# A change to a kernel

A Trainium2 kernel in raw Bass. Each change is traced through the code before it is run; then its result is given, and at the end why.

## The inputs

The reference program's inputs, by name, type and shape:

~~~text
x: float32 [4, 512, 512]
ctx_2048: float32 [4, 1024, 512]
mask_BxS2_bf1: bool [4, 1024]
L0_attn_wq_comp: float32 [512, 128]
L0_attn_wq_up: float32 [128, 2048]
L0_attn_wk: float32 [512, 128]
L0_attn_wv: float32 [512, 128]
L0_attn_q_norm_w: float32 [128]
L0_attn_k_norm_w: float32 [128]
L0_attn_sink_logit: float32 [16]
L0_attn_out_w1: float32 [4, 512, 512]
L0_attn_out_w2: float32 [2048, 512]
L0_xattn_Wq: float32 [512, 512]
L0_xattn_Wk: float32 [512, 128]
L0_xattn_Wv: float32 [512, 128]
L0_xattn_Wo: float32 [512, 512]
L0_ffn_w_gate: float32 [2048, 512]
L0_ffn_w_up: float32 [2048, 512]
L0_ffn_w_down: float32 [512, 2048]
~~~

## The kernel

This version passes the check below. Parts that the changes do not touch are left out, as marked.

~~~python
import concourse.bass as bass
from concourse import mybir
from contextlib import ExitStack
F32 = mybir.dt.float32
F32R = mybir.dt.float32r
BF16 = mybir.dt.bfloat16
U8 = mybir.dt.uint8
ALU = mybir.AluOpType
ACT = mybir.ActivationFunctionType
AXX = mybir.AxisListType.X
P = 128
B, T, D = 4, 512, 512
DC = D // P
TILES = B * T // P
TPB = T // P
H1 = 16
G1 = 4
GROUPS = H1 // G1
STEPS = TILES * GROUPS
SPB = TPB * GROUPS
ROT = 64
EPS_RMS = 1e-6
EPS_LN = 1e-5
QSCALE = 32 ** -0.5
F = 2048
FFN_CHUNKS = 24
MAGIC = 1.5 * 2.0 ** 23
EPS_Q = 1e-5
BIG = 1e30
def clear_semaphores(nc, sems):
    nums = sorted(s.num for s in sems)
    first = 0
    for k in range(1, len(nums) + 1):
        if k == len(nums) or nums[k] != nums[k - 1] + 1:
            nc.gpsimd.sem_clear(range(nums[first], nums[k - 1] + 1))
            first = k
class CrossFetch:
    def __init__(self, nc, stack, shared, ctx_t, wq, wk, wv):
        def sem(name):
            return stack.enter_context(nc.semaphore("x_" + name))
# ... lines 41 to 50 left out
    def early(self, sp):
        ctx_t, wq, wk, wv = self.sources
        sp.dma_start(self.wk, wk.rearrange("(c p) n -> p c n", p=P)).then_inc(self.wk_in, 16)
        for j in range(2):
            sp.dma_start(self.ctxT[:, j], ctx_t[0, :, j * 512:(j + 1) * 512].rearrange("(c p) n -> p c n", p=P)).then_inc(self.ctx_in[j], 16)
        sp.dma_start(self.wq, wq.rearrange("(c p) n -> p c n", p=P)).then_inc(self.wq_in, 16)
        sp.dma_start(self.wv, wv.rearrange("(c p) n -> p c n", p=P)).then_inc(self.wv_in, 16)
    def late(self, sp, x1_rows):
        for i in range(TPB):
            sp.dma_start(self.xt[:, i, :], x1_rows[i * P:(i + 1) * P, :]).then_inc(self.x1_in[i], 16)
def decoder_layer(nc, ins, out):
    x1 = nc.dram_tensor("x1_scratch", [B * T, D], F32, kind="Internal").ap()
    x2 = nc.dram_tensor("x2_scratch", [B * T, D], F32, kind="Internal").ap()
    ffn_quant = nc.dram_tensor("ffn_quant", [3, P, 8192], BF16, kind="Internal").ap()
    ffn_total = nc.dram_tensor("ffn_total", [3, P], F32, kind="Internal").ap()
    with ExitStack() as stack:
        shared = stack.enter_context(nc.sbuf_tensor("shared", [P, 9216], F32))
        ident = stack.enter_context(nc.sbuf_tensor("ident", [P, P], F32))
        ident_bf = stack.enter_context(nc.sbuf_tensor("ident_bf", [P, P], BF16))
        rows = stack.enter_context(nc.sbuf_tensor("rows", [P, 3, D], F32))
        x1_stored = [stack.enter_context(nc.semaphore(f"x1_stored{j}")) for j in range(2)]
        x2_stored = [stack.enter_context(nc.semaphore(f"x2_stored{j}")) for j in range(3)]
        w_mean = stack.enter_context(nc.sbuf_tensor("w_mean", [P, 3], F32))
        fetch = CrossFetch(nc, stack, shared, ins["ctx_2048"], ins["L0_xattn_Wq"], ins["L0_xattn_Wk"], ins["L0_xattn_Wv"])
        ffn_x = [shared[:, 8192 + j * D:8192 + (j + 1) * D] for j in range(2)]
        ffn_x_in = [stack.enter_context(nc.semaphore(f"ffn_x_in{j}")) for j in range(2)]
        ffn_in = [stack.enter_context(nc.semaphore(f"ffn_in{m}")) for m in range(3)]
# ... lines 78 to 87 left out
def phase_self_attention(nc, x_rows, x1_rows, wq_comp, wq_up, wk, wv, q_norm_w, k_norm_w, sink,
                         w1t, w2, c_rope, c_window, c_ident, shared, w_mean, ident, ident_bf, rows, x1_stored, ffn_w, ffn_quant, ffn_total, fetch):
    with ExitStack() as stack:
        def sb(name, shape, dt=F32):
            return stack.enter_context(nc.sbuf_tensor("a_" + name, shape, dt))
        def ps(name, shape=(P, 512)):
            return stack.enter_context(nc.psum_tensor("a_" + name, list(shape), F32))
        sems = []
        def sem(name):
            sems.append(stack.enter_context(nc.semaphore("a_" + name)))
            return sems[-1]
# ... lines 99 to 160 left out
        row_sum = sb("row_sum", [P, 2, G1])
        den = sb("den", [P, 2, G1])
        inv_den = sb("inv_den", [P, 2, G1])
        pT_hi = sb("pT_hi", [P, 2, G1 * P], F32R)
# ... lines 165 to 193 left out
        scores_made, s_max_ready, neg_max_ready = sem("scores_made"), sem("s_max_ready"), sem("neg_max_ready")
        sink_arg_ready, sink_exp_ready, exp_ready, den_ready, inv_ready, p_ready = (
            sem(n) for n in ("sink_arg_ready", "sink_exp_ready", "exp_ready", "den_ready", "inv_ready", "p_ready"))
        pT_made, pT_hi_ready, pT_lo_ready = sem("pT_made"), sem("pT_hi_ready"), sem("pT_lo_ready")
        a_made, aT_hi_ready, aT_lo_ready = sem("a_made"), sem("aT_hi_ready"), sem("aT_lo_ready")
# ... lines 199 to 206 left out
        CS = range(-9, STEPS + 3)
        def blocks(t):
            n4 = t % TPB
            return [n4 - 1, n4] if n4 else [n4]
        def tile_of(c, ahead):
            return (c + ahead) // 4 if (c + ahead) % 4 == 0 and 0 <= (c + ahead) // 4 < TILES else None
        def merged_heads(c):
            return range(4) if c == -8 else range(2 * (c + 9), 2 * (c + 9) + 2) if -8 < c < -1 else []
        def merge_bank(m):
            return (ps_s[:, 0:2, :], ps_s[:, 2:4, :], ps_pT[:, 0:1, :], ps_pT[:, 1:2, :])[m % 4].rearrange("p a n -> p (a n)")
# ... lines 217 to 221 left out
        def ffn_source(k):
            w, m = ffn_w[k // 8], k % 8
            if k // 8 < 2:
                return w[m // 2 * P:(m // 2 + 1) * P, m % 2 * 1024:(m % 2 + 1) * 1024]
            return w[2 * m * P:(2 * m + 2) * P, :].rearrange("(c p) n -> p c n", p=P)
        def chunk_view(buf, k):
            return buf.rearrange("p (c n) -> p c n", c=2) if k // 8 == 2 else buf
        def raw_part(m):
            at = rows[:, m - 5, :] if m >= 5 else work[:, m * 512:(m + 1) * 512]
            return at.rearrange("p (c n) -> p c n", c=DC)
# ... lines 232 to 235 left out
            def load_x(t):
                sp.dma_start(xt[:, t % XR1, :], x_rows[t * P:(t + 1) * P, :]).then_inc(x_in[t % XR1], 16)
            def load_merge(g):
                if g >= 2:
                    sp.wait_ge(w12_made, 4 * (g - 1))
                sp.dma_start(w1_raw[:, g % 2], w1t[g].rearrange("(c p) i -> p c i", p=P)).then_inc(w12_in[g % 2], 16)
                sp.dma_start(w2_raw[:, g % 2], w2[g * D:(g + 1) * D, :].rearrange("(c p) n -> p c n", p=P))\
                    .then_inc(w12_in[g % 2], 16)
# ... lines 244 to 258 left out
            def load_abs(k):
                if k == 0:
                    sp.wait_ge(w12_made, H1)
                if k >= 4:
                    sp.wait_ge(f_part_ready, k - 3)
                sp.dma_start(chunk_view(f_abs[:, k % 4, :], k), ffn_source(k)).then_inc(f_abs_in[k % 4], 16)
            def load_raw(k):
                if k >= 2:
                    sp.wait_ge(f_clip_ready, k - 1)
                sp.dma_start(chunk_view(f_raw[:, k % 2, :], k), ffn_source(k)).then_inc(f_raw_in[k % 2], 16)
            def store_quant(k):
                sp.wait_ge(f_quant_ready, k + 1)
                sp.dma_start(ffn_quant[k // 8, :, k % 8 * 1024:(k % 8 + 1) * 1024], f_quant[:, k % 2, :]).then_inc(f_stored[k % 2], 16)
            def store_sums(t):
                sp.wait_ge(f_sum_ready, t + 1)
                sp.dma_start(ffn_total[t:t + 1, :].rearrange("a p -> p a"), f_sum[:, t:t + 1]).then_inc(f_sum_out, 16)
            def load_sums(t):
                sp.wait_ge(f_sum_out, 16 * (t + 1))
                sp.dma_start(f_all[:, t, :], ffn_total[t:t + 1, :].broadcast_to([P, P])).then_inc(f_all_in, 16)
# ... lines 278 to 318 left out
            def split_part(m):
                act.wait_ge(part_in[m], 16)
                act.activation(parts[m][1], raw_part(m), ACT.Copy).then_inc(part_hi_ready, 1)
# ... lines 322 to 408 left out
        def _(dve):
# ... lines 410 to 415 left out
            def split_part(m):
                dve.wait_ge(part_hi_ready, m + 1)
                dve.tensor_tensor(out=parts[m][2], in0=raw_part(m), in1=parts[m][1].bitcast(F32), op=ALU.subtract)\
                    .then_inc(part_lo_ready, 1)
            for c in CS:
# ... lines 421 to 512 left out
                if 0 <= c < STEPS:
                    dve.wait_ge(den_ready, c + 1)
                    dve.reciprocal(inv_den[:, c % 2, :], den[:, c % 2, :]).then_inc(inv_ready, 1)
                if 0 <= c - 1 < STEPS:
                    k = c - 1
# ... lines 518 to 522 left out
        def _(pool):
            pool.wait_ge(const_ready, 4)
            pool.wait_ge(const_in, 96)
            def rotate(x, tmp, n4, heads, mul_ready, count, rope_ready):
                cos = rope[:, n4, 0:2, :].rearrange("p a c -> p (a c)").unsqueeze(1).to_broadcast([P, heads, ROT])
                nsin = rope[:, n4, 2:3, :].to_broadcast([P, heads, 32])
                psin = rope[:, n4, 3:4, :].to_broadcast([P, heads, 32])
                pool.tensor_tensor(out=tmp[:, :, 0, :], in0=x[:, :, 0:ROT], in1=cos, op=ALU.mult).then_inc(mul_ready, 1)
                pool.tensor_tensor(out=tmp[:, :, 1, 0:32], in0=x[:, :, 32:64], in1=nsin, op=ALU.mult).then_inc(mul_ready, 1)
                pool.tensor_tensor(out=tmp[:, :, 1, 32:64], in0=x[:, :, 0:32], in1=psin, op=ALU.mult).then_inc(mul_ready, 1)
                pool.wait_ge(mul_ready, count)
                pool.tensor_tensor(out=x[:, :, 0:ROT], in0=tmp[:, :, 0, :], in1=tmp[:, :, 1, :], op=ALU.add).then_inc(rope_ready, 1)
            for c in CS:
# ... lines 536 to 555 left out
                if 0 <= c < STEPS:
# ... lines 557 to 561 left out
                    pool.wait_ge(exp_ready, 4 * c + 4)
                    pool.tensor_tensor(out=den[:, c % 2, :], in0=row_sum[:, c % 2, :], in1=sink_exp[:, c % 2, :], op=ALU.add)\
                        .then_inc(den_ready, 1)
                    pool.wait_ge(inv_ready, c + 1)
                    pool.tensor_tensor(out=p[:, c % 2, :, 0:w], in0=p[:, c % 2, :, 0:w],
                                       in1=inv_den[:, c % 2, :].unsqueeze(2).to_broadcast([P, G1, w]), op=ALU.mult).then_inc(p_ready, 1)
# ... lines 568 to 573 left out
            def three(out_ap, hi, lo, rhs_hi, rhs_lo, start, stop):
                pe.matmul(out_ap, hi, rhs_hi, start=start, stop=False)
                pe.matmul(out_ap, hi, rhs_lo, start=False, stop=False)
                return pe.matmul(out_ap, lo, rhs_hi, start=False, stop=stop)
# ... lines 578 to 592 left out
            def queries_read(c):
                if 0 <= c + 1 < STEPS:
                    pe.wait_ge(qT_lo_ready, c + 2)
# ... lines 596 to 711 left out
HX, HPG, DH = 16, 4, 32
GX = HX // HPG
S = 1024
KB = S // P
MASKED = 2.0 ** 127
HEADS = B * HX
ROWS = 3 * DH
def phase_cross_attention(nc, x1_rows, x2_rows, ctx_t, mask, wo, c_slopes, c_slope_cols, c_key_rows, shared, ident, rows, x1_stored,
                          x2_stored, fetch, ffn_quant, ffn_in, ffn_x, ffn_x_in):
    with ExitStack() as stack:
        def sb(name, shape, dt=F32):
            return stack.enter_context(nc.sbuf_tensor("x_" + name, shape, dt))
        def ps(name, shape):
            return stack.enter_context(nc.psum_tensor("x_" + name, list(shape), F32))
        sems = []
        def sem(name):
            sems.append(stack.enter_context(nc.semaphore("x_" + name)))
            return sems[-1]
        half_neg = sb("half_neg", [P, TPB])
        slopes = sb("slopes", [P, HX])
        slope_cols = sb("slope_cols", [P, HX, 4])
        wq_sb, wk_sb, wv_sb, ctxT, xt = fetch.wq, fetch.wk, fetch.wv, fetch.ctxT, fetch.xt
        hT = sb("hT", [P, DC, T])
        wo_sb = sb("wo", [P, DC, D])
        mask_u8 = sb("mask_u8", [P, S], U8)
        mask_row = sb("mask_row", [P, 512])
        any_valid = sb("any_valid", [P, 2])
        stats = sb("stats", [P, TPB, 6])
        mv = sb("mv", [P, TPB, 2])
        ln_var = sb("ln_var", [P, TPB])
        ln_rstd = sb("ln_rstd", [P, TPB])
        ln_bias = sb("ln_bias", [P, TPB])
        q_hi = sb("q_hi", [P, T], F32R)
        q_lo = sb("q_lo", [P, T], F32R)
        k_hi = sb("k_hi", [P, S], F32R)
        k_lo = sb("k_lo", [P, S], F32R)
        Q = sb("Q", [P, HX, T], F32R)
        K = sb("K", [P, GX, S], F32R)
        V = sb("V", [P, 2, KB, GX, 3 * DH], F32R)
        maxes = sb("maxes", [P, 2, P])
        p = sb("p", [P, 3, 2, T])
        p_hi = sb("p_hi", [P, 4, 2, T], F32R)
        p_lo = sb("p_lo", [P, 3, 2, T], F32R)
        key_rows = p[:, 0:1, :, :].rearrange("p a j n -> p (a j n)")
        pv_lo = sb("pv_lo", [P, T])
        num = sb("num", [P, 2, T])
        den = sb("den", [P, 2, T])
        aT = sb("aT", [P, GX + 1, T])
        x1t = rows
        ps_a = ps("ps_a", (P, 2, 512))
        ps_b = ps("ps_b", (P, 2, 512))
        ps_o = [ps(f"ps_o{k}", (P, 512)) for k in range(2)]
        ps_j = ps("ps_j", (P, 512))
        ps_x = ps("ps_x", (P, 512))
        rows_in, cols_in = sem("rows_in"), sem("cols_in")
        wk_in, wv_in, wq_in, ctx_in, x1_in = fetch.wk_in, fetch.wv_in, fetch.wq_in, fetch.ctx_in, fetch.x1_in
        wo_in, mask_in = sem("wo_in"), sem("mask_in")
        res_in = [sem(f"res_in{j}") for j in range(3)]
        last_in, last_stored = sem("last_in"), sem("last_stored")
        q_spread = [sem(f"q_spread{g}") for g in range(GX)]
        k_spread = [sem(f"k_spread{g}") for g in range(GX)]
        ones_ready, half_ready, q_rows_ready, k_rows_ready, mask_ready, valid_ready = (
            sem(n) for n in ("ones_ready", "half_ready", "q_rows_ready", "k_rows_ready", "mask_ready", "valid_ready"))
        stats_ready, mv_ready, var_ready, rstd_ready, bias_ready, h_ready = (
            sem(n) for n in ("stats_ready", "mv_ready", "var_ready", "rstd_ready", "bias_ready", "h_ready"))
        first_k_made, first_k_hi_ready, first_k_lo_ready, first_norm_made, first_hT_ready, first_q_made, first_q_hi_ready, first_q_ready = (
            sem(n) for n in ("first_k_made", "first_k_hi_ready", "first_k_lo_ready", "first_norm_made", "first_hT_ready", "first_q_made",
                             "first_q_hi_ready", "first_q_ready"))
        first_heads_hi_ready, first_heads_dup_ready, first_heads_lo_ready = (
            sem(n) for n in ("first_heads_hi_ready", "first_heads_dup_ready", "first_heads_lo_ready"))
        job_made, job_hi_ready, job_read = sem("job_made"), sem("job_hi_ready"), sem("job_read")
        norm_made, norm_read = sem("norm_made"), sem("norm_read")
        a_ready, slope_ready, max_ready, max_made, max_row_ready = (
            sem(n) for n in ("a_ready", "slope_ready", "max_ready", "max_made", "max_row_ready"))
        b_ready, exp_ready, hi_ready, lo_ready, pv_done = (
            sem(n) for n in ("b_ready", "exp_ready", "hi_ready", "lo_ready", "pv_done"))
        o_copied, num_ready, inv_ready, aT_ready = (
            sem(n) for n in ("o_copied", "num_ready", "inv_ready", "aT_ready"))
        UNITS = [(c, r) for c in range(-2, HEADS + 1) for r in range(4)]
        ORDER = (("Q", 2, 0), ("Q", 3, 0), ("K", 0, 1), ("K", 1, 1), ("V", 0, 1), ("out", 0, -1), ("out", 1, -1), ("out", 2, -1),
                 ("out", 3, -1), ("Q", 0, 1), ("V", 1, 1), ("Q", 1, 1))
        pieces, finished, finished_at = {}, [], {}
        def add_job(u, job):
            for k in range(4):
                pieces[divmod(u + k, 4)] = job, k
            finished.append(job)
            finished_at[divmod(u + 3, 4)] = job
        add_job(-4, ("V", 0, 0))
        add_job(0, ("V", 1, 0))
        for b in range(B):
            for n, (name, i, later) in enumerate(ORDER):
                if 0 <= b + later < B:
                    add_job(4 * HX * b + 5 * (n + 1 if b == 0 and n < 5 else n), (name, i, b + later))
        def norm_of(c, r):
            b, hh = divmod(c, HX)
            i = hh - (2 if b else 3)
            return (i, b + 1) if r == 3 and 0 <= c < HEADS and 0 <= i < TPB and b + 1 < B else None
        def jobs_until(name, part, batch):
            return finished.index((name, part, batch)) + 1
        def unit_before(c, r):
            return (c, r - 1) if r else (c - 1, 3)
        def q_stage(g, b):
            return (p_hi[:, g, 0, :], p_lo[:, g, 0, :]) if b == 0 and g < 2 else (q_hi[:, :], q_lo[:, :])
        def scores_bank(n):
            return ps_b if n < 8 and n % 2 else ps_a
        def queries_spread(g, b):
            return 192 * (b + 1) - (96 if g == 0 else 0)
        def last_rows(i):
            return hT[:, 0, :] if i == 0 else x1t[:, (TPB * (B - 1) + i) % 3, :]
        stack.callback(clear_semaphores, nc, sems + fetch.sems + x1_stored)
        block = stack.enter_context(nc.Block())
        @block.sync
        def _(sp):
            def load_x1(b, i):
                sp.dma_start(xt[:, i, :], x1_rows[b * T + i * P:b * T + (i + 1) * P, :]).then_inc(x1_in[i], 16)
            def load_ctx(b, j):
                sp.dma_start(ctxT[:, j], ctx_t[b, :, j * 512:(j + 1) * 512].rearrange("(c p) n -> p c n", p=P))\
                    .then_inc(ctx_in[j], 16)
            def load_mask(b):
                sp.dma_start(mask_u8[:, :], mask[b:b + 1, :].broadcast_to([P, S])).then_inc(mask_in, 16)
            def load_residual(b, i):
                k = TPB * b + i
                if k >= 3:
                    sp.wait_ge(x2_stored[k % 3], 16 * (k // 3))
                sp.dma_start(x1t[:, k % 3, :], x1_rows[k * P:(k + 1) * P, :]).then_inc(res_in[k % 3], 16)
            def store_x2(b, i):
                k = TPB * b + i
                sp.wait_ge(job_read, jobs_until("out", i, b))
                sp.dma_start(x2_rows[k * P:(k + 1) * P, :], x1t[:, k % 3, :]).then_inc(x2_stored[k % 3], 16)
            def spread_keys(b, g):
                if b:
                    sp.wait_ge(job_read, jobs_until("K", 1, b))
                    sp.wait_ge(b_ready, 4 * (HX * (b - 1) + HPG * (g + 1)))
                else:
                    sp.wait_ge(first_k_lo_ready, 2)
                    sp.wait_ge(k_rows_ready, 2 if g else 1)
                sp.wait_ge(mask_ready, 2 * (b + 1))
                rows = slice(g * DH, (g + 1) * DH)
                sp.dma_start(K[0:DH, g, :].bitcast(F32), k_hi[rows, :].bitcast(F32)).then_inc(k_spread[g], 16)
                sp.dma_start(K[DH:2 * DH, g, :].bitcast(F32), k_lo[rows, :].bitcast(F32)).then_inc(k_spread[g], 16)
                sp.dma_start(K[2 * DH:3 * DH, g, :].bitcast(F32), k_hi[rows, :].bitcast(F32)).then_inc(k_spread[g], 16)
                for j in range(2):
                    sp.dma_start(K[ROWS + 2:ROWS + 3, g, j * 512:(j + 1) * 512].bitcast(F32), mask_row[32 * j:32 * j + 1, :])\
                        .then_inc(k_spread[g], 16)
            def spread_queries(b, g):
                if b or g >= 2:
# ... lines 858 to 860 left out
                if b:
                    sp.wait_ge(b_ready, 4 * (HX * (b - 1) + HPG * (g + 1)))
                hi, lo = q_stage(g, b)
                for j in range(2 if b == g == 0 else 0, HPG):
                    rows = slice(j * DH, (j + 1) * DH)
                    sp.dma_start(Q[0:DH, HPG * g + j, :].bitcast(F32), hi[rows, :].bitcast(F32)).then_inc(q_spread[g], 16)
                    sp.dma_start(Q[DH:2 * DH, HPG * g + j, :].bitcast(F32), hi[rows, :].bitcast(F32)).then_inc(q_spread[g], 16)
                    sp.dma_start(Q[2 * DH:3 * DH, HPG * g + j, :].bitcast(F32), lo[rows, :].bitcast(F32)).then_inc(q_spread[g], 16)
            load_mask(0)
            spread_keys(0, 0)
# ... lines 871 to 936 left out
        def _(act):
# ... lines 938 to 940 left out
            def normed(b, i):
                act.wait_ge(bias_ready, TPB * b + i + 1)
                act.activation(xt[:, i, :], xt[:, i, :], ACT.Identity, scale=ln_rstd[:, i:i + 1], bias=ln_bias[:, i:i + 1])\
                    .then_inc(h_ready, 1)
            def evacuate(name, i, b):
# ... lines 946 to 948 left out
                        for g in range(GX):
                            act.wait_ge(k_spread[g], 80 * b)
                    act.activation(k_hi[:, i * 512:(i + 1) * 512], ps_j[:, :], ACT.Copy).then_inc(job_hi_ready, 1)
                if name == "Q":
                    if b and i == 0:
                        act.wait_ge(q_spread[3], queries_spread(3, b - 1))
                    elif b or i == 3:
                        act.wait_ge(q_spread[i - 1], queries_spread(i - 1, b))
                    act.activation(q_hi[:, :], ps_j[:, :], ACT.Copy, scale=QSCALE).then_inc(job_hi_ready, 1)
                if name == "V":
                    if b >= 2:
                        act.wait_ge(pv_done, 4 * HX * (b - 1))
                    act.activation(V[:, b % 2, 4 * i:4 * i + 4, :, 0:DH], ps_j[:, :].rearrange("p (t g d) -> p t g d", g=GX, d=DH),
                                   ACT.Copy).then_inc(job_hi_ready, 1)
            def first_k(i):
                act.wait_ge(first_k_made, i + 1)
                act.activation(k_hi[:, i * 512:(i + 1) * 512], ps_b[:, i, :], ACT.Copy).then_inc(first_k_hi_ready, 1)
            def key_rows_of(groups):
                act.activation(K[ROWS:ROWS + 4, groups, :], key_rows[ROWS:ROWS + 4, :].unsqueeze(1).broadcast_to(
                    [4, groups.stop - groups.start, S]), ACT.Copy).then_inc(k_rows_ready, 1)
            first_k(0)
            act.wait_ge(rows_in, 32)
            key_rows_of(slice(0, 1))
            for i in range(TPB):
                normed(0, i)
            first_k(1)
            for i in range(TPB):
                act.wait_ge(first_norm_made, i + 1)
                bank = (ps_a[:, 0, :], ps_a[:, 1, :], ps_o[0][:, :], ps_o[1][:, :])[i]
                act.activation(hT[:, :, i * P:(i + 1) * P], bank.rearrange("p (c n) -> p c n", c=DC), ACT.Copy)\
                    .then_inc(first_hT_ready, 1)
            def first_q_hi(i):
                act.wait_ge(first_q_made, i + 1)
                act.activation(q_stage(i, 0)[0], (ps_j[:, :], ps_x[:, :])[i], ACT.Copy, scale=QSCALE).then_inc(first_q_hi_ready, 1)
            act.wait_ge(first_q_made, 1)
            for j in range(2):
                act.activation(Q[0:DH, j, :], ps_j[j * DH:(j + 1) * DH, :], ACT.Copy, scale=QSCALE).then_inc(first_heads_hi_ready, 1)
            for j in range(2):
                act.wait_ge(first_heads_hi_ready, j + 1)
                act.activation(Q[DH:2 * DH, j, :], Q[0:DH, j, :].bitcast(F32), ACT.Copy).then_inc(first_heads_dup_ready, 1)
            act.wait_ge(first_heads_lo_ready, 2)
            first_q_hi(0)
            key_rows_of(slice(1, GX))
            act.wait_ge(k_rows_ready, 2)
            for c, r in UNITS:
                v, b = 4 * c + r, c // HX
                work = 0 <= c < HEADS
                if work:
                    act.wait_ge(b_ready, v + 1)
                    if r == 0 and c % HX == 0:
                        act.wait_ge(valid_ready, b + 1)
                    if v >= 3:
                        act.wait_ge(lo_ready, v - 2)
                    act.activation(p[:, v % 3, :, :], ps_b[:, :, :], ACT.Exp, scale=any_valid[:, b % 2:b % 2 + 1]).then_inc(exp_ready, 1)
                done = finished_at.get(unit_before(c, r))
                if done and done[0] != "out":
                    evacuate(*done)
                if (c, r) == (-1, 0):
                    first_q_hi(1)
                if norm_of(*unit_before(c, r)):
                    i, later = norm_of(*unit_before(c, r))
                    act.wait_ge(norm_made, TPB * (later - 1) + i + 1)
                    act.activation(hT[:, :, i * P:(i + 1) * P], ps_x[:, :].rearrange("p (c n) -> p c n", c=DC), ACT.Copy)\
                        .then_inc(norm_read, 1)
                if r == 1 and norm_of(c, 3):
                    normed(norm_of(c, 3)[1], norm_of(c, 3)[0])
                if r == 3 and c >= 1:
                    k = c - 1
                    j, G = k % HPG, k // HPG
                    act.wait_ge(pv_done, 4 * c)
                    if k >= 1:
                        act.wait_ge(num_ready, k)
                    act.activation(pv_lo[0:DH, :], ps_o[k % 2][DH:2 * DH, :], ACT.Copy).then_inc(o_copied, 1)
                    if j == 0 and G >= 2:
                        act.wait_ge(aT_ready, G - 1)
                    act.activation(den[j * DH:(j + 1) * DH, G % 2, :], ps_o[k % 2][2 * DH:3 * DH, :], ACT.Copy).then_inc(o_copied, 1)
                if work:
                    act.wait_ge(exp_ready, v + 1)
                    if c:
                        act.wait_ge(pv_done, v - 3)
                    elif r < 2:
                        act.wait_ge(q_spread[r], queries_spread(r, 0))
                    act.activation(p_hi[:, r], p[:, v % 3], ACT.Copy).then_inc(hi_ready, 1)
        @block.vector
        def _(dve):
            dve.memset(half_neg[:, :], -0.5).then_inc(half_ready, 1)
            def statistics(b, i):
                k = TPB * b + i
                dve.wait_ge(x1_in[i], 16 * (b + 1))
                dve.bn_stats(out=stats[:, i, :], in_=xt[:, i, :]).then_inc(stats_ready, 1)
                dve.wait_ge(stats_ready, k + 1)
                dve.bn_aggr(out=mv[:, i, :], in_=stats[:, i, :]).then_inc(mv_ready, 1)
            def variances(b):
                dve.wait_ge(mv_ready, TPB * (b + 1))
                dve.tensor_scalar(ln_var[:, :], mv[:, :, 1], EPS_LN, None, ALU.add).then_inc(var_ready, 1)
            def biases(b):
                dve.wait_ge(rstd_ready, b + 1)
                for i in range(TPB):
                    dve.tensor_scalar(ln_bias[:, i:i + 1], mv[:, i, 0:1], ln_rstd[:, i:i + 1], -1.0, ALU.mult, ALU.mult)\
                        .then_inc(bias_ready, 1)
            def mask_to_row(b):
                dve.wait_ge(mask_in, 16 * (b + 1))
                if b:
                    for g in range(GX):
                        dve.wait_ge(k_spread[g], 80 * b)
                for j in range(2):
                    dve.tensor_scalar(mask_row[32 * j:32 * j + 1, :], mask_u8[32 * j:32 * j + 1, j * 512:(j + 1) * 512],
                                       MASKED, MASKED, ALU.mult, ALU.subtract).then_inc(mask_ready, 1)
            def valid(b):
                dve.wait_ge(mask_in, 16 * (b + 1))
                dve.tensor_reduce(out=any_valid[:, b % 2:b % 2 + 1], in_=mask_u8[:, :], axis=AXX, op=ALU.max).then_inc(valid_ready, 1)
            def evacuate(name, i, b):
                done = jobs_until(name, i, b)
                dve.wait_ge(job_made, done)
                if name == "K":
                    dve.wait_ge(job_hi_ready, highs_until[(name, i, b)])
                    cols = slice(i * 512, (i + 1) * 512)
                    dve.tensor_tensor(out=k_lo[:, cols], in0=ps_j[:, :], in1=k_hi[:, cols].bitcast(F32), op=ALU.subtract)\
                        .then_inc(job_read, 1)
                if name == "Q":
                    dve.wait_ge(job_hi_ready, highs_until[(name, i, b)])
                    dve.scalar_tensor_tensor(out=q_lo[:, :], in0=ps_j[:, :], scalar=QSCALE, in1=q_hi[:, :].bitcast(F32),
                                             op0=ALU.mult, op1=ALU.subtract).then_inc(job_read, 1)
                if name == "V":
                    dve.wait_ge(job_hi_ready, highs_until[(name, i, b)])
                    at = V[:, b % 2, 4 * i:4 * i + 4, :, :]
                    dve.tensor_tensor(out=at[:, :, :, DH:2 * DH],
                                      in0=ps_j[:, :].rearrange("p (t g d) -> p t g d", g=GX, d=DH),
                                      in1=at[:, :, :, 0:DH].bitcast(F32), op=ALU.subtract).then_inc(job_read, 1)
                if name == "out":
                    residual(ps_j, TPB * b + i)
            def residual(bank, k):
                dve.wait_ge(res_in[k % 3], 16 * (k // 3 + 1))
                dve.tensor_tensor(out=x1t[:, k % 3, :], in0=bank[:, :], in1=x1t[:, k % 3, :], op=ALU.add).then_inc(job_read, 1)
            def last_residual(bank, i):
                k = TPB * (B - 1) + i
                if i:
                    dve.wait_ge(res_in[k % 3], 16 * 5)
                else:
                    dve.wait_ge(last_in, 16)
                dve.tensor_tensor(out=last_rows(i), in0=bank, in1=last_rows(i), op=ALU.add).then_inc(job_read, 1)
            def slope_columns(c):
                if c >= 2:
                    dve.wait_ge(max_made, c - 1)
                at = maxes[:, c % 2, :].rearrange("p (j a) -> p j a", a=32)
                dve.tensor_reduce(out=at[:, :, 0:3], in_=slope_cols[:, c % HX, 0:3].unsqueeze(1).broadcast_to([P, TPB, 3]).unsqueeze(3),
                                  axis=AXX, op=ALU.max).then_inc(slope_ready, 1)
            def numerator(k):
                j, G = k % HPG, k // HPG
                dve.wait_ge(o_copied, 2 * k + 2)
                if j == 0 and G >= 2:
                    dve.wait_ge(aT_ready, G - 1)
                dve.tensor_tensor(out=num[j * DH:(j + 1) * DH, G % 2, :], in0=ps_o[k % 2][0:DH, :], in1=pv_lo[0:DH, :], op=ALU.add)\
                    .then_inc(num_ready, 1)
            def inverse(G, k):
                if k == 0:
                    dve.wait_ge(o_copied, 2 * HPG * (G + 1))
                part = den[:, G % 2, k * P:(k + 1) * P]
                dve.reciprocal(part, part).then_inc(inv_ready, 1)
            highs, highs_until = 0, {}
            for done in finished:
                if done[0] in ("K", "Q", "V"):
                    highs += 1
                    highs_until[done] = highs
            def first_k(i):
                dve.wait_ge(first_k_made, i + 1)
                dve.wait_ge(first_k_hi_ready, i + 1)
                cols = slice(i * 512, (i + 1) * 512)
                dve.tensor_tensor(out=k_lo[:, cols], in0=ps_b[:, i, :], in1=k_hi[:, cols].bitcast(F32), op=ALU.subtract)\
                    .then_inc(first_k_lo_ready, 1)
            for i in range(TPB):
                statistics(0, i)
            variances(0)
            first_k(0)
            biases(0)
            mask_to_row(0)
            first_k(1)
            valid(0)
            dve.wait_ge(cols_in, 16)
            dve.wait_ge(ones_ready, 1)
            for c in range(2):
                slope_columns(c)
            dve.wait_ge(rows_in, 32)
            dve.tensor_copy(Q[ROWS:ROWS + 4, 0:HPG, :], slopes[ROWS:ROWS + 4, 0:HPG].unsqueeze(2).broadcast_to([4, HPG, T]))\
                .then_inc(q_rows_ready, 1)
            def first_q_lo(i):
                hi, lo = q_stage(i, 0)
                dve.wait_ge(first_q_hi_ready, i + 1)
                dve.scalar_tensor_tensor(out=lo, in0=(ps_j[:, :], ps_x[:, :])[i], scalar=QSCALE, in1=hi.bitcast(F32),
                                         op0=ALU.mult, op1=ALU.subtract).then_inc(first_q_ready, 1)
            dve.wait_ge(first_q_made, 1)
            for j in range(2):
                dve.wait_ge(first_heads_hi_ready, j + 1)
                dve.scalar_tensor_tensor(out=Q[2 * DH:3 * DH, j, :], in0=ps_j[j * DH:(j + 1) * DH, :], scalar=QSCALE,
                                         in1=Q[0:DH, j, :].bitcast(F32), op0=ALU.mult, op1=ALU.subtract).then_inc(first_heads_lo_ready, 1)
            first_q_lo(0)
            for c, r in UNITS:
                b, hh = c // HX, c % HX
                if 0 <= c + 2 < HEADS:
                    h2, n = (c + 2) % HX, 4 * (c + 2) + r
                    dve.wait_ge(a_ready, n + 1)
                    if c >= 0 and r == 0:
                        dve.wait_ge(max_made, c + 1)
                    dve.tensor_reduce(out=maxes[:, c % 2, 32 * r + 3:32 * r + 4], in_=scores_bank(n)[:, :, :], axis=mybir.AxisListType.XY,
                                      op=ALU.max).then_inc(max_ready, 1)
                done = finished_at.get(unit_before(c, r))
                if (c, r) == (-1, 0):
                    first_q_lo(1)
                if done:
                    evacuate(*done)
                if r == 1 and c >= 2:
                    numerator(c - 2)
                if r == 2 and 0 <= c + 1 < HEADS:
                    dve.wait_ge(max_made, c + 2)
                    for j in range(TPB):
                        dve.tensor_copy(Q[ROWS:ROWS + 4, (c + 1) % HX, j * P:(j + 1) * P], ps_x[32 * j:32 * j + 4, 0:P])\
                            .then_inc(max_row_ready, 1)
                if r == 3 and 2 <= c + 3 < HEADS:
                    slope_columns(c + 3)
                if r == 3 and c >= 5:
                    inverse((c - 5) // HPG, (c - 5) % HPG)
                if 0 <= c < HEADS:
                    first = 0 if b else 1
                    if b + 1 < B and hh == first:
                        statistics(b + 1, r)
# ... lines 1174 to 1182 left out
            for k in range(4):
                inverse(HEADS // HPG - 1, k)
            for i in range(TPB):
                dve.wait_ge(job_made, len(finished) + i + 1)
                last_residual((ps_j[:, :], ps_x[:, :], ps_a[:, 0, :], ps_a[:, 1, :])[i], i)
        @block.gpsimd
        def _(pool):
            def deviations(b):
                pool.wait_ge(var_ready, b + 1)
                pool.tensor_tensor(out=ln_rstd[:, :], in0=ln_var[:, :], in1=half_neg[:, :], op=ALU.pow).then_inc(rstd_ready, 1)
            def normalise(G):
                pool.wait_ge(num_ready, HPG * (G + 1))
                pool.wait_ge(inv_ready, 4 * (G + 1))
                if G >= GX + 1:
                    pool.wait_ge(job_made, jobs_until("out", 3, (G - GX - 1) // GX))
                pool.tensor_tensor(out=aT[:, G % (GX + 1), :], in0=num[:, G % 2, :], in1=den[:, G % 2, :], op=ALU.mult).then_inc(aT_ready, 1)
            pool.memset(maxes[:, :, :], 0.0).then_inc(ones_ready, 1)
            pool.memset(V[:, :, :, :, 2 * DH:].bitcast(F32), 1.0).then_inc(ones_ready, 1)
            pool.wait_ge(half_ready, 1)
            deviations(0)
# ... lines 1203 to 1205 left out
            pool.wait_ge(valid_ready, 1)
            pool.tensor_copy(Q[ROWS:ROWS + 4, HPG:, :], slopes[ROWS:ROWS + 4, HPG:].unsqueeze(2).broadcast_to([4, HX - HPG, T]))\
                .then_inc(q_rows_ready, 1)
            pool.wait_ge(q_rows_ready, 2)
            for c, r in UNITS:
                v, b, hh = 4 * c + r, c // HX, c % HX
                if 0 <= c < HEADS:
                    pool.wait_ge(hi_ready, v + 1)
                    if v >= 3:
                        pool.wait_ge(pv_done, v - 2)
                    else:
                        pool.wait_ge(q_spread[1], queries_spread(1, 0))
                    pool.tensor_tensor(out=p_lo[:, v % 3], in0=p[:, v % 3], in1=p_hi[:, r].bitcast(F32), op=ALU.subtract).then_inc(lo_ready, 1)
                if r == 3 and c >= 8 and c % HPG == 0:
                    normalise((c - 8) // HPG)
                if 0 <= c < HEADS and b + 1 < B and (hh, r) == (1 if b else 2, 0):
                    deviations(b + 1)
            normalise(HEADS // HPG - 1)
        @block.tensor
        def _(pe):
            def piece(name, i, b, r):
# ... lines 1227 to 1239 left out
                if name == "out":
                    if r == 0 and i == 0:
                        pe.wait_ge(aT_ready, GX * (b + 1))
                    if r == 0 and i == 0 and b == 0:
                        pe.wait_ge(wo_in, 16)
# ... lines 1245 to 1251 left out
            for i in range(TPB):
                bank = (ps_a[:, 0, :], ps_a[:, 1, :], ps_o[0][:, :], ps_o[1][:, :])[i]
                pe.wait_ge(h_ready, i + 1)
                for a in range(DC):
                    last = pe.transpose(bank[:, a * P:(a + 1) * P], xt[:, i, a * P:(a + 1) * P], ident[:, :])
                last.then_inc(first_norm_made, 1)
            pe.wait_ge(wq_in, 16)
            pe.wait_ge(first_hT_ready, TPB)
            for k in range(DC):
                last = pe.matmul(ps_j[:, :], wq_sb[:, k, 0:P], hT[:, k, :], start=(k == 0), stop=(k == DC - 1))
            last.then_inc(first_q_made, 1)
            pe.wait_ge(wv_in, 16)
            pe.wait_ge(q_rows_ready, 2)
            pe.wait_ge(first_heads_dup_ready, 1)
            pe.wait_ge(first_heads_lo_ready, 1)
            before = norms = 0
            for c, r in UNITS:
                v, b, hh = 4 * c + r, c // HX, c % HX
                g = hh // HPG
                if 0 <= c < HEADS:
                    if r == 0:
                        pe.wait_ge(max_row_ready, TPB * (c + 1))
                    if v:
                        pe.wait_ge(exp_ready, v)
                    else:
                        pe.wait_ge(max_ready, 8)
                    for j in range(2):
                        kb = 2 * r + j
                        last = pe.matmul(ps_b[:, j, :], K[0:ROWS + 4, g, kb * P:(kb + 1) * P], Q[0:ROWS + 4, hh, :],
                                         start=True, stop=True)
                    last.then_inc(b_ready, 1)
                if 0 <= c + 2 < HEADS:
                    h2, b2, n = (c + 2) % HX, (c + 2) // HX, 4 * (c + 2) + r
                    g2 = h2 // HPG
                    if r == 0 and h2 % HPG == 0:
                        if n:
                            pe.wait_ge(q_spread[g2], queries_spread(g2, b2))
                        pe.wait_ge(k_spread[g2], 80 * (b2 + 1))
                    if n == 0:
                        pe.wait_ge(first_k_lo_ready, 2)
                    if n == 4:
                        pe.wait_ge(first_heads_dup_ready, 2)
                        pe.wait_ge(first_heads_lo_ready, 2)
                    if n == 8:
                        pe.wait_ge(q_spread[0], queries_spread(0, 0))
                    if n >= 2:
                        pe.wait_ge(max_ready, n if n > 8 else n - 1)
                    for j in range(2):
                        last = pe.matmul(scores_bank(n)[:, j, :], Q[0:ROWS + 3, h2, r * P:(r + 1) * P], K[0:ROWS + 3, g2, j * 512:(j + 1) * 512],
                                         start=True, stop=True)
                    last.then_inc(a_ready, 1)
                if c == -2:
                    last = pe.matmul(ps_x[:, :], wq_sb[:, r, P:2 * P], hT[:, r, :], start=(r == 0), stop=(r == DC - 1))
                    if r == DC - 1:
                        last.then_inc(first_q_made, 1)
                if r == 1 and 0 <= c + 1 < HEADS:
                    pe.wait_ge(max_ready, 4 * (c + 2))
                    pe.wait_ge(slope_ready, c + 2)
                    if c >= 0:
                        pe.wait_ge(max_row_ready, TPB * (c + 1))
                    else:
                        pe.wait_ge(first_q_ready, 2)
                    if norm_of(c, 3) or norm_of(c - 1, 3):
                        pe.wait_ge(norm_read, norms)
                    pe.transpose(ps_x[:, 0:P], maxes[:, (c + 1) % 2, :], ident[:, :]).then_inc(max_made, 1)
                w = v - 3
                if 0 <= w < 4 * HEADS:
                    kw, rw = divmod(w, 4)
                    bw, gw = kw // HX, (kw % HX) // HPG
                    if rw == 0 and kw >= 2:
                        pe.wait_ge(o_copied, 2 * (kw - 1))
                        pe.wait_ge(num_ready, kw - 1)
                    if w == 0:
                        pe.wait_ge(ones_ready, 2)
                    if rw in (0, 2) and kw % HX == 0:
                        pe.wait_ge(job_read, jobs_until("V", rw // 2, bw))
                    bank = ps_o[kw % 2]
                    pe.wait_ge(lo_ready, w + 1)
                    for j in range(2):
                        vs = V[:, bw % 2, 2 * rw + j, gw, :]
                        pe.matmul(bank[0:ROWS, :], vs, p_hi[:, rw, j], start=(rw == 0 and j == 0), stop=False)
                        last = pe.matmul(bank[0:ROWS, :], vs, p_lo[:, w % 3, j], start=False, stop=(rw == 3 and j == 1))
                    last.then_inc(pv_done, 1)
                if (c, r) in pieces:
                    job, k = pieces[(c, r)]
                    if k == 0:
                        if before:
                            pe.wait_ge(job_read, before)
                        else:
                            pe.wait_ge(first_q_ready, 1)
                    last = piece(*job, k)
                    if k == 3:
                        last.then_inc(job_made, 1)
                        before += 1
                if norm_of(c, r):
                    i, later = norm_of(c, r)
                    pe.wait_ge(h_ready, TPB * later + i + 1)
                    pe.wait_ge(max_row_ready, TPB * (c + 2))
                    if i == 0:
                        pe.wait_ge(job_made, jobs_until("Q", 3, later - 1))
                    for a in range(DC):
                        last = pe.transpose(ps_x[:, a * P:(a + 1) * P], xt[:, i, a * P:(a + 1) * P], ident[:, :])
                    last.then_inc(norm_made, 1)
                    norms += 1
            banks = (ps_j[:, :], ps_x[:, :], ps_a[:, 0, :], ps_a[:, 1, :])
            pe.wait_ge(job_read, before)
            pe.wait_ge(max_row_ready, TPB * HEADS)
            pe.wait_ge(max_ready, 4 * HEADS)
            for k in range(GX):
                G = GX * (B - 1) + k
                pe.wait_ge(aT_ready, G + 1)
                for i in range(TPB):
                    last = pe.matmul(banks[i], aT[:, G % (GX + 1), i * P:(i + 1) * P], wo_sb[:, k, :], start=(k == 0), stop=(k == GX - 1))
                    if k == GX - 1:
                        last.then_inc(job_made, 1)
FC = F // P
QB = 128.0
HB = 256
XR = 7
NQ = TILES * 4
def phase_feed_forward(nc, x2_rows, out_rows, c_had, shared, ident, ident_bf, x2_stored, w_mean, ffn_quant, ffn_in, ffn_x, ffn_x_in):
    with ExitStack() as stack:
        def sb(name, shape, dt=F32):
            return stack.enter_context(nc.sbuf_tensor("f_" + name, shape, dt))
        def ps(name, shape, dt=F32):
            return stack.enter_context(nc.psum_tensor("f_" + name, list(shape), dt))
        sems = []
        def sem(name):
            sems.append(stack.enter_context(nc.semaphore("f_" + name)))
            return sems[-1]
        half_neg = sb("half_neg", [P, 1])
        had_raw = sb("had_raw", [P, 2, HB])
        had = sb("had", [P, 2, HB], F32R)
        wg = shared[:, 0:4096].bitcast(BF16).rearrange("p (c n) -> p c n", c=DC)
        wu = shared[:, 4096:8192].bitcast(BF16).rearrange("p (c n) -> p c n", c=DC)
        wd = sb("wd", [P, FC, D], BF16)
        warm = sb("warm", [P, 1])
        x_rest = sb("x_rest", [P, XR - 2, D])
        xt = ffn_x + [x_rest[:, j, :] for j in range(XR - 2)]
        y_out = sb("y_out", [P, 2, D])
        stats = sb("stats", [P, 6])
# ... lines 1393 to 1440 left out
        def quarter(c, lag):
            return divmod(c - lag, 4) if 0 <= c - lag < NQ else None
        VECTOR_TILES = (0, TILES - 1)
# ... lines 1444 to 1457 left out
        def between_halves(eng, n, half):
            eng.wait_ge(fA_ready, 4 * (n + 1))
            if n >= 2:
                eng.wait_ge(fT_made, 4 * (n - 1))
            eng.tensor_tensor(out=fB[:, n % 2, half * 1024:(half + 1) * 1024], in0=fA[:, 0:1024], in1=fA[:, 1024:],
                               op=ALU.subtract if half else ALU.add).then_inc(fB_ready, 1)
# ... lines 1464 to 1484 left out
            def quantise(m, half):
                part = zr[:, m % 2, half * 1024:(half + 1) * 1024]
                act.activation(part, part, ACT.Copy, scale=z_max[:, 3:4], bias=MAGIC).then_inc(z_round_ready, 1)
                act.wait_ge(z_round_ready, 2 * m + half + 1)
                if m >= 1:
                    act.wait_ge(zqT_made, 2 * (m - 1) + half + 1)
                act.activation(zq[:, half * 1024:(half + 1) * 1024], part, ACT.Relu, scale=-1.0, bias=clip_bias[:, :])\
                    .then_inc(zq_ready, 1)
# ... lines 1493 to 1744 left out
def kernel(**inputs):
# ... lines 1746 to 1752 left out
    for name, a in {**inputs, **shape_constants()}.items():
# ... lines 1754 to 1756 left out
        ins[name] = nc.dram_tensor("in_" + name, a.shape, mybir.dt.from_np(a.dtype), kind="ExternalInput").ap()
    out = nc.dram_tensor("out", (B, T, D), F32, kind="ExternalOutput").ap()
# ... lines 1759 to 1762 left out
~~~

## The check

Each version is built for the chip and then run in the instruction-level simulator with its race detector on. The run must end, and the outputs must be finite and agree with the reference within bounds. A version can fail by a data race, a semaphore race, a deadlock, NaN or inf, wrong values, a read of memory that it has not written, or a refusal by the build. The simulator fills memory that was never written with NaN and refuses most reads of bytes that still belong to an earlier tile.

## Change 1, to the kernel above

~~~diff
--- before.py
+++ after.py
@@ -785,8 +785,8 @@
             sem(n) for n in ("a_ready", "slope_ready", "max_ready", "max_made", "max_row_ready"))
         b_ready, exp_ready, hi_ready, lo_ready, pv_done = (
             sem(n) for n in ("b_ready", "exp_ready", "hi_ready", "lo_ready", "pv_done"))
-        o_copied, num_ready, inv_ready, aT_ready = (
-            sem(n) for n in ("o_copied", "num_ready", "inv_ready", "aT_ready"))
+        o_copied, den_copied, num_ready, inv_ready, aT_ready = (
+            sem(n) for n in ("o_copied", "den_copied", "num_ready", "inv_ready", "aT_ready"))
         UNITS = [(c, r) for c in range(-2, HEADS + 1) for r in range(4)]
         ORDER = (("Q", 2, 0), ("Q", 3, 0), ("K", 0, 1), ("K", 1, 1), ("V", 0, 1), ("out", 0, -1), ("out", 1, -1), ("out", 2, -1),
                  ("out", 3, -1), ("Q", 0, 1), ("V", 1, 1), ("Q", 1, 1))
@@ -1014,14 +1014,10 @@
                     normed(norm_of(c, 3)[1], norm_of(c, 3)[0])
                 if r == 3 and c >= 1:
                     k = c - 1
-                    j, G = k % HPG, k // HPG
                     act.wait_ge(pv_done, 4 * c)
                     if k >= 1:
                         act.wait_ge(num_ready, k)
                     act.activation(pv_lo[0:DH, :], ps_o[k % 2][DH:2 * DH, :], ACT.Copy).then_inc(o_copied, 1)
-                    if j == 0 and G >= 2:
-                        act.wait_ge(aT_ready, G - 1)
-                    act.activation(den[j * DH:(j + 1) * DH, G % 2, :], ps_o[k % 2][2 * DH:3 * DH, :], ACT.Copy).then_inc(o_copied, 1)
                 if work:
                     act.wait_ge(exp_ready, v + 1)
                     if c:
@@ -1095,14 +1091,16 @@
                                   axis=AXX, op=ALU.max).then_inc(slope_ready, 1)
             def numerator(k):
                 j, G = k % HPG, k // HPG
-                dve.wait_ge(o_copied, 2 * k + 2)
+                dve.wait_ge(pv_done, 4 * k + 4)
                 if j == 0 and G >= 2:
                     dve.wait_ge(aT_ready, G - 1)
+                dve.tensor_copy(den[j * DH:(j + 1) * DH, G % 2, :], ps_o[k % 2][2 * DH:3 * DH, :]).then_inc(den_copied, 1)
+                dve.wait_ge(o_copied, k + 1)
                 dve.tensor_tensor(out=num[j * DH:(j + 1) * DH, G % 2, :], in0=ps_o[k % 2][0:DH, :], in1=pv_lo[0:DH, :], op=ALU.add)\
                     .then_inc(num_ready, 1)
             def inverse(G, k):
                 if k == 0:
-                    dve.wait_ge(o_copied, 2 * HPG * (G + 1))
+                    dve.wait_ge(den_copied, HPG * (G + 1))
                 part = den[:, G % 2, k * P:(k + 1) * P]
                 dve.reciprocal(part, part).then_inc(inv_ready, 1)
             highs, highs_until = 0, {}
@@ -1321,6 +1319,7 @@
                     if rw == 0 and kw >= 2:
                         pe.wait_ge(o_copied, 2 * (kw - 1))
                         pe.wait_ge(num_ready, kw - 1)
+                        pe.wait_ge(den_copied, kw - 1)
                     if w == 0:
                         pe.wait_ge(ones_ready, 2)
                     if rw in (0, 2) and kw % HX == 0:
~~~

### Trace

1. The diff, hunk by hunk.
 - Semaphore list: adds `den_copied`, made by `sem(...)`, so it joins `sems` and its clear at the end.
 - ACT unit loop, `r == 3 and c >= 1`: removes the wait on `aT_ready` and the ACT copy of `ps_o[k % 2][2 * DH:3 * DH, :]` into `den`. `o_copied` now rises by one per head instead of two.
 - DVE `numerator(k)`: waits `pv_done` at `4 * k + 4`, copies the denominator into `den` with `den_copied`, then waits `o_copied` at `k + 1` before the add.
 - DVE `inverse(G, k)`: its wait becomes `den_copied` at `HPG * (G + 1)`.
 - PE, before a head's first value matmul: adds `pe.wait_ge(den_copied, kw - 1)`. The neighbouring line `pe.wait_ge(o_copied, 2 * (kw - 1))` is context and is not altered.

2. The new name. `den_copied` gets one increment per `numerator` call, from DVE only. `numerator(c - 2)` runs at `r == 1 and c >= 2`, so heads 0, 1, 2 are done at units (2,1), (3,1), (4,1). Whether the semaphore total still fits cannot be formed from the printed lines; the growth is one.

3. Is the new copy legal? It reads PSUM partitions 64 to 95 in fp32 and writes `den` rows `j*32` to `j*32+31` in fp32. The Trainium skill's PSUM page lets VectorE read PSUM, and there is one input. Start partitions are 64 for the input and 0, 32, 64 or 96 for the output, the same forms as the removed ACT instruction. A copy with one PSUM input also has no pair of SBUF inputs in different quadrants. Legal.

4. Can the DVE copy collide with ACT in one bank? ACT's `pv_lo` copy reads `ps_o[k % 2]` partitions 32 to 63, and DVE's copy reads 64 to 95; now nothing orders the two. The Trainium skill's page on PSUM says a collision takes the same bank and the same 32-partition quadrant, and that different quadrants of one bank ran clean. The later add reads partitions 0 to 31, again another quadrant. No conflict between these readers.

5. Can the copy read before the matmuls end, or be overwritten? For head 0, `pv_done >= 4` means w = 0 to 3 have completed, and each increment sits on the last matmul of its w. The next writer of `ps_o[0]` is head 2 at w = 8, which waits `num_ready >= 1` and `den_copied >= 1`. Both sides are ordered.

6. Is `den` safe on reuse? `den[:, G % 2, :]` is rewritten for G = 2 after `aT_ready >= 1`, the wait that already stood on DVE, now above the copy; `normalise(0)` has read the slot by then. `inverse` reads the copies after `den_copied >= 4 * (G + 1)`, which only DVE's own four copies per group can meet. The add then writes `num`, a different tensor. `pv_lo` is rewritten by ACT only after `num_ready >= k`. These close.

7. The `o_copied` count. Producers after the change: only `act.activation(pv_lo[0:DH, :], ...).then_inc(o_copied, 1)`, once for each k = c - 1 at unit (c, 3). After head k is copied the value is k + 1. Consumers: DVE waits `k + 1`, which agrees. PE waits `2 * (kw - 1)`, a number that fitted two increments per head. Does this wait ask for heads that have not yet been computed?

8. First trip, kw = 2. PE reaches rw == 0 at w = 8, v = 11, unit (2,3), and waits `o_copied >= 2`, so heads 0 and 1. ACT copies head 0 at (1,3) after `pv_done >= 4`. It copies head 1 at (2,3) after `pv_done >= 8`, whose last increment is w = 7, issued by PE at v = 10, unit (2,2), before this wait. ACT also needs `num_ready >= 1`, from `numerator(0)` at DVE (2,1). That in turn needs `pv_done >= 4` and `o_copied >= 1`; both arrive. ACT's exponent at (2,3) needs `b_ready >= 12`, and PE issues that score matmul earlier in unit (2,3), above the wait. So this trip passes, though PE now stands until ACT has copied head 1, where formerly two increments from head 0 were enough.

9. Second trip, kw = 3. w = 12, v = 15, unit (3,3). PE waits `o_copied >= 4`, so heads 0 to 3. ACT's copy for head 2 is at unit (3,3), k = 2, behind `pv_done >= 12`, met by w = 11 at PE (3,2), and `num_ready >= 2`, from `numerator(1)` at DVE (3,1). That brings `o_copied` to 3. The fourth increment belongs to k = 3, at ACT unit (4,3), behind `act.wait_ge(pv_done, 4 * c)` with c = 4, that is `pv_done >= 16`.

10. What can bring `pv_done` to 16? Only w = 12 to 15, on PE. All four stand after the wait of step 9 in PE's program: w = 12 is the very matmul group that this wait guards. So PE waits for ACT's increment for head 3, and that increment waits for PE's matmuls for head 3.

11. Might another increment of `o_copied` help? In the printed code, the only remaining `then_inc(o_copied, 1)` in the ACT loop is in the `r == 3` branch; the second one left with the removed lines. The ACT `evacuate` is partly left out, but its visible part serves the K, Q and V jobs and waits on spread semaphores. ACT itself stops even earlier: at unit (4,0) `act.wait_ge(b_ready, 17)` needs PE's score matmul of unit (4,0), which lies after PE's stop in (3,3). So ACT does not reach (4,3) in any schedule.

12. Could the formula hold for later heads anyway? At head kw the wait asks for 2kw - 2 copies, while at most kw can have been made when w = 4kw begins. 2kw - 2 <= kw only for kw <= 2. The first failing head is therefore 3 of 64, and no timing changes that.

13. Does another fault come first? Up to unit (3,3) only `numerator(0)` and `numerator(1)` run with the new copy, and steps 3 to 6 close those. `inverse` starts at c >= 5 and the end section comes later still, so neither is reached. The lines left out around DVE's loop end and in `spread_queries` do not touch this cycle.

14. Weighing. The new copy, its order and its bank use appear sound. The PE wait on `o_copied` kept the factor of two after its producer lost one of its two increments, and from head 3 on it demands a copy that depends on the waiting matmul itself. PE, ACT, DVE and the pool should then all stand, and the run is expected not to end. The stop is certain on every schedule, whereas nothing else found is even possible before it.

Verdict before the run: it deadlocks (chance of passing: 2 in 100).

### Result

The version deadlocked.

~~~text
DeadlockException: Deadlock detected!
simulate(): machine quiescent with 6 timeline(s) still parked — deadlock:
  Core 0: PE waits for ACT, ACT waits for PE.
  Core 0: PE is stuck at I-14557 (EventSemaphore, just before kernel.py:1331): x_o_copied (Sem200) is 3 and must be >= 4. ACT I-10039 (Activation, kernel.py:1020) would add 1, but comes 20 instructions after I-10007, where ACT is stuck; 60 more instructions would add to it.
  Core 0: ACT is stuck at I-10007 (EventSemaphore, just before kernel.py:1002): x_b_ready (Sem205) is 16 and must be >= 17. PE I-14576 (Matmult, kernel.py:1278) would add 1, but comes 15 instructions after I-14557, where PE is stuck; 239 more instructions would add to it.
  Core 0: PL is stuck at I-13464 (TensorTensor, kernel.py:1216): x_pv_done (Sem201) is 12 and must be >= 13. PE I-14562 (Matmult, kernel.py:1332) would add 1, but comes 5 instructions after I-14557, where PE is stuck; 243 more instructions would add to it.
  Core 0: DVE is stuck at I-11944 (EventSemaphore, just before kernel.py:1150): x_a_ready (Sem210) is 24 and must be >= 25. PE I-14579 (Matmult, kernel.py:1298) would add 1, but comes 17 instructions after I-14557, where PE is stuck; 231 more instructions would add to it.
  Core 0: SP is stuck at I-9501 (EventSemaphore, just before kernel.py:850): x_job_read (Sem213) is 4 and must be >= 6. DVE I-11963 (TensorTensor, kernel.py:1062) would add 1, but comes 12 instructions after I-11944, where DVE is stuck; 39 more instructions would add to it.
~~~

## Trying a fix

Steps 7 to 12 found this fault. PE's line has `x_o_copied` at 3 while kw = 3 asks for 4, and ACT's line has `x_b_ready` at 16 below 17, behind that wait. One copy per head needs the count `kw - 1`; no other printed wait keeps the doubled count.

~~~diff
--- before.py
+++ after.py
@@ -1318,5 +1318,5 @@
                     bw, gw = kw // HX, (kw % HX) // HPG
                     if rw == 0 and kw >= 2:
-                        pe.wait_ge(o_copied, 2 * (kw - 1))
+                        pe.wait_ge(o_copied, kw - 1)
                         pe.wait_ge(num_ready, kw - 1)
                         pe.wait_ge(den_copied, kw - 1)
~~~

At head kw the wait now asks for the `pv_lo` copies through head kw - 2, exactly the last readers of the reused `ps_o` bank on ACT. At kw = 3 it needs 2, available before the stop. `num_ready` and `den_copied` cover the DVE reads. The remaining risk is a left-out use of `o_copied` near the end of DVE's loop, or a fault that the early stop hid; both seem small. Chance of passing: 91 in 100.

The patched version passed the check.

The run confirms that the check passes with `kw - 1`; the patched version was not run on a chip. The patch cures the fault and keeps both copies where the change put them. It asks again for heads 0 to kw-2, as the kernel did before the change. The forecast's left-out use of `o_copied` was a guess, and the run met no fault there.

## Why change 1 failed

The deciding rule comes from the code: a wait must not need an increment that lies behind it. Before the change two increments per head protected PE's wait, since heads 0 to kw-2 gave exactly 2(kw-1). The message shows PE's wait breaking the rule. A chip would hang as well (not run): the Trainium skill's page on hangs lists unsatisfiable semaphore waits as a cause.

The trace in hindsight. The forecast before the first run was right. Steps 9 and 10 decided it, and they hold. Step 11's stop of ACT at unit (4,0) agrees with the message, and so does step 12's bound, which names head 3 as the first to fail.

Step 11 touched the partly unseen `evacuate`; the message names the `pv_lo` activation as the next increment, with 60 more, which are heads 4 to 63. Step 4 goes too far where it says that nothing orders the two copies. For heads k = 0 to 59, DVE's `a_ready` wait at unit (k+2,1) needs a PE matmul that follows PE's wait on `exp_ready`, and that wait counts ACT's exponent of unit (k+2,0), which follows the `pv_lo` copy of head k in ACT's queue. Its conclusion does not need this order, and holds. Step 4's quadrant argument rests on the skill's PSUM page; the patched version keeps those copies and passes, which settles nothing about the chip.

To carry over. When a change alters how many times a semaphore is raised, recount every wait on that semaphore, including unchanged lines beside an added wait, and find the first trip whose threshold exceeds what can have been raised by then.
